# A change to a kernel

A Trainium2 kernel in Tile. Each change is traced through the code before it is run; then its result is given, and at the end why.

## The inputs

From the reference program:

~~~python
kernel_name = 'mk_gnn_resnorm_d1_gnn_r8_1e477b'
_drawn_inputs = setup_inputs
def setup_inputs(seed: int=0):
    np.random.seed(seed)
    _w = jnp.asarray
    def _rec_inputs():
        import jax
        import jax.numpy as jnp
        _gk = jax.random.key(seed)
        x = -8.776e-05 + 1 * jax.random.normal(jax.random.fold_in(_gk, 1), (1250, 512), jnp.float32)
        _s = jax.random.randint(jax.random.fold_in(_gk, 2), (10000,), 0, 1250, jnp.int32)
        _d = jax.random.randint(jax.random.fold_in(_gk, 3), (10000,), 0, 1250, jnp.int32)
        _loop = jnp.arange(1250, dtype=jnp.int32)
        src = jnp.concatenate([_s, _d, _loop])
        dst = jnp.concatenate([_d, _s, _loop])
        _o = jnp.argsort(dst, stable=True)
        src = src[_o]
        dst = dst[_o]
        return (x, src, dst)
    x, src, dst = _rec_inputs()
    def _L0_gnn_setup():
        import jax, jax.numpy as jnp
        import numpy as np
        N_NODES = 1250
        IN_F = 512
        OUT_F = 512
        N_EDGES = 20000
        GRID_SIZE = 5
        SPLINE_ORDER = 3
        ALPHA = 0.2
        def _grid():
            step = 2.0 / GRID_SIZE
            return jnp.arange(-SPLINE_ORDER, GRID_SIZE + SPLINE_ORDER + 1, dtype=jnp.float32) * step - 1.0
        def _b_splines(x, grid):
            x = x[..., None]
            bases = ((x >= grid[:-1]) & (x < grid[1:])).astype(x.dtype)
            for p in range(1, SPLINE_ORDER + 1):
                left = (x - grid[:-(p + 1)]) / (grid[p:-1] - grid[:-(p + 1)]) * bases[..., :-1]
                right = (grid[p + 1:] - x) / (grid[p + 1:] - grid[1:-p]) * bases[..., 1:]
                bases = left + right
            return bases
        key = jax.random.key(seed)
        k1, k2, k3, k4, k5, k6 = jax.random.split(key, 6)
        h = jax.random.normal(k1, (N_NODES, IN_F), dtype=jnp.float32)
        edge_index = jax.random.randint(k2, (2, N_EDGES), 0, N_NODES, dtype=jnp.int64)
        xav = float(np.sqrt(2.0 / (IN_F + OUT_F))) * 1.414
        W = jax.random.normal(k3, (IN_F, OUT_F), dtype=jnp.float32) * xav
        a = jax.random.normal(k4, (2 * OUT_F, 1), dtype=jnp.float32) * float(np.sqrt(2.0 / (2 * OUT_F + 1)))
        base_w = jax.random.normal(k5, (OUT_F, IN_F), dtype=jnp.float32) * xav
        n_coef = GRID_SIZE + SPLINE_ORDER
        spline_w = jax.random.normal(k6, (OUT_F, IN_F, n_coef), dtype=jnp.float32) * 0.1
        return {'h': h, 'W': W, 'a': a, 'base_w': base_w, 'spline_w': spline_w, 'edge_index': edge_index}
    _L0_gnn_all = _L0_gnn_setup()
    _L0_gnn_in = {k: v for k, v in _L0_gnn_all.items() if k in ('W', 'a', 'base_w', 'spline_w')}
    del _L0_gnn_all
    return {'x': x, 'src': src, 'dst': dst, 'L0_gnn_W': _L0_gnn_in['W'], 'L0_gnn_a': _L0_gnn_in['a'], 'L0_gnn_base_w': _L0_gnn_in['base_w'], 'L0_gnn_spline_w': _L0_gnn_in['spline_w']}
def setup_inputs(seed=0):
    import zlib
    import numpy as np
    out = dict(_drawn_inputs(seed))
    spreads = {}
    factors = {}
    for name, (base, spread) in spreads.items():
        noise = np.random.default_rng([zlib.crc32(name.encode()), seed]).standard_normal(out[name].shape)
        drawn = base * np.exp(spread * noise) if base else spread * noise
        out[name] = jnp.asarray(drawn.astype(out[name].dtype))
    for name, factor in factors.items():
        out[name] = (out[name] * factor).astype(out[name].dtype)
    return out
~~~

## The kernel

This version passes the check below. Parts that the changes do not touch are left out, as marked.

~~~python
import math
from contextlib import ExitStack
import concourse.bass as bass
import concourse.tile as tile
from concourse import mybir
from concourse.bass import ds
from concourse._compat import with_exitstack
FT = mybir.dt.float32
FR = mybir.dt.float32r
BF = mybir.dt.bfloat16
I32 = mybir.dt.int32
I16 = mybir.dt.int16
AF = mybir.ActivationFunctionType
OP = mybir.AluOpType
AX = mybir.AxisListType
PSUM = bass.MemoryType.PSUM
N = 1250
F = 512
E = 21250
NT = (E + 127) // 128
RC = (N + 127) // 128
FC = F // 128
WIN = 48
CB = 256
NB = (N + CB - 1) // CB
PAD_DST = 1 << 14
GROUPS = [[0, 1], [2, 3, 4, 5, 6, 7, 8, 9]]
PH1_DMA = True
BATCH = 12
def rows(q):
    return min(128, N - q * 128)
def win_base(t):
    c = (2 * t + 1) * 64 * N // E
    return max(0, min(N - WIN, c - WIN // 2))
@with_exitstack
def gat_kan(ctx: ExitStack, tc: tile.TileContext, x, xt, src, dst, wbase, wt, avec, wk, out):
# ... lines 37 to 42 left out
    with tc.If(rv < E):
        with tc.tile_pool(name="gen", bufs=1, space=bass.MemoryType.DRAM) as dp:
# ... lines 45 to 47 left out
def general_counts(tc, src, dst, cgen):
    nc = tc.nc
    with tc.tile_pool(name="gc", bufs=1) as cp, tc.tile_pool(name="gw", bufs=2) as wp, \
            tc.tile_pool(name="gp", bufs=1, space=PSUM) as pp:
        io = cp.tile([128, RC * 128], I32)
        nc.gpsimd.iota(io, pattern=[[1, RC * 128]], base=0, channel_multiplier=0)
# ... lines 54 to 58 left out
        for q0 in range(0, RC, 2):
            ps = [[pp.tile([128, 512], FT, name=f"gps{h}{b}") for b in range(3)] for h in range(2)]
# ... lines 61 to 64 left out
            with tc.For_i(0, NT, 1) as t:
# ... lines 66 to 68 left out
                fi = wp.tile([128, 2], FT)
                nc.vector.tensor_copy(fi, ii)
                ohr = wp.tile([128, 256], BF)
                nc.vector.tensor_scalar(ohr, iof[:, q0 * 128:q0 * 128 + 256], fi[:, 0:1], None, op0=OP.is_equal)
                ohc = wp.tile([128, N], BF)
                nc.vector.tensor_scalar(ohc, iof[:, :N], fi[:, 1:2], None, op0=OP.is_equal)
                for h in range(2):
                    for b, (c0, w) in enumerate(spans):
                        nc.tensor.matmul(ps[h][b][:, :w], ohr[:, h * 128:(h + 1) * 128], ohc[:, c0:c0 + w],
                                         start=False, stop=False, skip_group_check=True)
            for h in range(2):
                cs = wp.tile([128, N], FT, name="gcs")
# ... lines 81 to 86 stand in the diff
        self.x, self.xt, self.src, self.dst, self.wbase = x, xt, src, dst, wbase
        self.wt, self.avec, self.wk, self.out, self.cgen, self.flag = wt, avec, wk, out, cgen, flag
        self.sfx = "" if cgen is None else "_g"
        self.fast = cgen is None
    def pool(self, ctx, name, **kw):
        return ctx.enter_context(self.tc.tile_pool(name=name + self.sfx, reuse_waits="tile", **kw))
    def bank(self, i, name):
        return self.pp.tile([128, 512], FT, name=name, tag=f"b{i}")
    def run(self):
        with ExitStack() as ctx:
            self.ctx = ctx
            self.pp = self.pool(ctx, "psum", bufs=1, space=PSUM)
            self.cp = self.pool(ctx, "const", bufs=1)
            self.consts()
            with ExitStack() as c1:
                self.c1 = c1
                self.p1 = self.pool(c1, "ph1", bufs=1)
# ... lines 104 to 110 stand in the diff
                self.phase2()
    def consts(self):
        nc, cp = self.nc, self.cp
        self.tsh = cp.tile([128, N], FT, name="tsh")
        self.sp = cp.tile([128, RC], FT, name="sp")
        self.ident = cp.tile([128, 128], FT, name="ident")
        self.acc = cp.tile([128, 16], FT, name="acc")
        nc.gpsimd.memset(self.acc, 0.0)
        self.bias = cp.tile([128, 8], FT, name="bias")
        for i, v in enumerate([1.5, 0.5, -0.5, -1.5, -2.0, 2.0, 2.0 * math.sqrt(3.0), 1e-5]):
# ... lines 121 to 127 stand in the diff
    def load_head(self, hp, tp):
        nc = self.nc
        if self.fast:
            self.di = hp.tile([128, NT], I32, name="di")
            self.si = hp.tile([128, NT], I32, name="si")
            self.wb = hp.tile([128, NT], I32, name="wb")
            nc.sync.dma_start(self.di, self.dst)
            nc.scalar.dma_start(self.si, self.src)
            nc.sync.dma_start(self.wb, bass.AP(tensor=self.wbase.tensor, offset=self.wbase.offset,
                                               ap=[[0, 128], [1, NT]]))
        self.av = tp.tile([128, FC, 2], FT, name="av")
        nc.sync.dma_start(self.av, self.avec)
# ... lines 140 to 147 stand in the diff
            self.io = hp.tile([128, 64, 2], BF, name="io")
            nc.gpsimd.iota(self.io, pattern=[[2, 64], [1, 2]], base=0, channel_multiplier=0,
                           allow_small_or_imprecise_dtypes=True)
# ... lines 151 to 176 stand in the diff
        dup = [128, NT, 2]
        self.cw = hp.tile(dup, BF, name="cw")
        nc.vector.tensor_tensor(self.cw, di[:, :, None].to_broadcast(dup), wb[:, :, None].to_broadcast(dup),
                                OP.subtract)
        ri = hp.tile([128, NT], I32, name="ri")
        qi = hp.tile([128, NT], I32, name="qi")
        nc.vector.tensor_single_scalar(ri, si, 127, op=OP.bitwise_and)
        nc.vector.tensor_single_scalar(qi, si, 7, op=OP.logical_shift_right)
        self.rd = hp.tile(dup, BF, name="rd")
        nc.vector.tensor_copy(self.rd, ri[:, :, None].to_broadcast(dup))
        gf = hp.tile([128, NT], FT, name="gf")
        nc.vector.tensor_scalar(gf, qi, 5.0, None, op0=OP.is_ge)
        ex = hp.tile([128, NT], FT, name="ex")
        nc.vector.tensor_scalar(ex, qi, 4.0, 127.0, op0=OP.mult, op1=OP.add)
        nc.vector.scalar_tensor_tensor(ri, gf, -20.0, ex, op0=OP.mult, op1=OP.add)
        nc.vector.tensor_single_scalar(qi, ri, 23, op=OP.logical_shift_left)
        wq = qi.bitcast(FT)
        self.wg = hp.tile([128, NT, 2, 2], BF, name="wg")
        nc.vector.tensor_tensor(self.wg[:, :, 1, :], wq[:, :, None].to_broadcast(dup),
                                gf[:, :, None].to_broadcast(dup), OP.mult)
        nc.vector.tensor_tensor(self.wg[:, :, 0, :], wq[:, :, None].to_broadcast(dup), self.wg[:, :, 1, :],
# ... lines 198 to 203 stand in the diff
                             skip_group_check=True)
    def onehots(self, op, t0, nb):
# ... lines 206 to 221 stand in the diff
            while c < c0 + WIN:
                b = c // CB
                w = min(c0 + WIN, (b + 1) * CB) - c
                o = self.pc[b][:, :2 * CB].rearrange("p (g c) -> p g c", g=2)
# ... lines 226 to 231 stand in the diff
        nc = self.nc
        ws = self.bank(0, "ws")
        for k in range(FC):
            for o in range(FC):
                nc.tensor.matmul(ws[:, 2 * k:2 * k + 2], self.wts[:, o, k * 128:(k + 1) * 128], self.av[:, o],
                                 start=(o == 0), stop=(o == FC - 1))
        self.wa = tp.tile([128, FC, 2], FT, name="wa")
        nc.scalar.copy(self.wa.rearrange("p k j -> p (k j)"), ws[:, :2 * FC])
    def logits_st(self, tp):
        nc = self.nc
        st = self.bank(1, "st")
        for q in range(RC):
            R = rows(q)
# ... lines 245 to 249 left out
        R = rows(RC - 1)
        nc.scalar.copy(sv[:, :2 * RC - 2], st[:, :2 * RC - 2])
        nc.scalar.copy(sv[:R, 2 * RC - 2:], st[:R, 2 * RC - 2:2 * RC])
    def logits_t(self, tp):
        nc = self.nc
        mn = tp.tile([128, 5], FT, name="mn")
        tb = []
        for b, (q0, q1) in enumerate([(0, 4), (4, 8), (8, 10)]):
            t = self.bank([0, 2, 1][b], f"tb{b}")
            w = 0
            for q in range(q0, q1):
                R = rows(q)
# ... lines 262 to 266 left out
    def logits_shift(self, mn, tb):
# ... lines 268 to 276 left out
        R = rows(RC - 1)
        nc.vector.tensor_scalar(self.sp[:, :RC - 1], self.sv[:, :RC - 1, 0], mn[:, 3:4], None, op0=OP.add)
        nc.vector.tensor_scalar(self.sp[:R, RC - 1:], self.sv[:R, RC - 1, 0:1], mn[:R, 3:4], None, op0=OP.add)
    def counts(self, q):
        nc = self.nc
        R = rows(q)
        if not self.fast:
            C = self.CC[:, q % 2, :N].bitcast(FT)
            nc.sync.dma_start(C[:R], self.cgen[q, :R, :])
            return C
        g, d = divmod(q, 5)
        C = self.CC[:, q % 2]
        full = NB - 1
        nc.vector.tensor_scalar(C[:R, :full * CB].rearrange("p (b c) -> p b c", c=CB), self.pk[:R, :full, g, :],
                                4 * d, 15, op0=OP.logical_shift_right, op1=OP.bitwise_and)
        w = N - full * CB
# ... lines 293 to 332 stand in the diff
        if w < 256:
            self.nc.gpsimd.memset(self.ath[:, :, w:].bitcast(FT), 0.0)
            self.nc.gpsimd.memset(self.atl[:, :, w:].bitcast(FT), 0.0)
# ... lines 336 to 355 stand in the diff
        nc.scalar.copy(self.agg[g][:, fc, o:o + w], ps[:, :w])
    def weights(self, ip, by_dma):
        nc = self.nc
        wh = self.wp.tile([128, 2, F], FR, name="wh")
        wl = self.wp.tile([128, 2, F], FR, name="wl")
        if by_dma:
            nc.gpsimd.dma_start(wh, self.wk[ip])
            nc.scalar.activation(wl, wh.bitcast(FT), AF.Copy, scale=-1.0)
            nc.gpsimd.dma_start(wl, self.wk[ip], accum_op=OP.add)
        else:
            wf = self.wp.tile([128, 2, F], FT, name="wf")
            nc.sync.dma_start(wf, self.wk[ip])
            nc.scalar.copy(wh, wf)
            nc.vector.tensor_tensor(wl, wf, wh, OP.subtract)
        return wh, wl
    def f_temps(self, g, it):
        nc = self.nc
        fc, c, o, n, cap = it
        if c == 4:
            fs = []
            for j in range(2):
                s = self.cl.tile([128, cap], FT, name="a" if j else "a2")[:, :n]
                nc.scalar.activation(s, self.agg[g][:, fc + j, o:o + n], AF.Silu)
                fs.append((s, -6.0))
            return fs
        u = self.agg[g][:, fc, o:o + n]
        a = self.cl.tile([128, cap], FT, name="a")[:, :n]
        a2 = self.cl.tile([128, cap], FT, name="a2")[:, :n]
        v2 = self.cl.tile([128, cap], FT, name="v2")[:, :n]
        b = self.bias
        nc.scalar.activation(a, u, AF.Abs, scale=2.5, bias=b[:, c:c + 1])
        nc.scalar.activation(a, a, AF.Abs, bias=b[:, 4:5])
        nc.scalar.activation(a, a, AF.Relu, scale=-1.0, bias=b[:, 5:6])
# ... lines 389 to 421 stand in the diff
        r = slice((q - piece[0]) * 128, (q - piece[0]) * 128 + R)
        (fh, fl), (wh, wl) = f[j], w
        p = ps[:R, :]
        nc.tensor.matmul(p, fh[:, r], wh[:, j], start=first, stop=False)
        nc.tensor.matmul(p, fh[:, r], wl[:, j], start=False, stop=False)
        nc.tensor.matmul(p, fl[:, r], wh[:, j], start=False, stop=last)
    def residual(self, q, ps, y, st, xf):
        nc = self.nc
        R = rows(q)
        nc.vector.scalar_tensor_tensor(y[:R], ps[:R, :], -1.0 / 6.0, xf[:R], op0=OP.mult, op1=OP.add,
                                       accum_out=st[:R, 0:1])
    def norm(self, q, y, st, jk):
        nc = self.nc
        R = rows(q)
        nc.vector.tensor_single_scalar(st[:R, 1:2], st[:R, 0:1], -1.0 / F, op=OP.mult)
        nc.scalar.activation(jk[:R], y[:R], AF.Square, bias=st[:R, 1:2], accum_out=st[:R, 2:3])
        nc.scalar.activation(st[:R, 3:4], st[:R, 2:3], AF.Sqrt, bias=self.bias[:R, 7:8], scale=1.0 / F)
        nc.vector.reciprocal(st[:R, 3:4], st[:R, 3:4])
        nc.vector.tensor_tensor(st[:R, 2:3], st[:R, 1:2], st[:R, 3:4], OP.mult)
        nc.scalar.activation(y[:R], y[:R], AF.Identity, bias=st[:R, 2:3], scale=st[:R, 3:4])
        nc.sync.dma_start(self.out[q * 128:q * 128 + R, :], y[:R])
    def phase1(self):
        nc = self.nc
        G0 = GROUPS[0]
        ce = ExitStack()
# ... lines 447 to 457 stand in the diff
                TA = sum(1 for t in range(NT) if win_base(t) < 256)
# ... lines 459 to 477 stand in the diff
                    for g in range(2):
# ... lines 479 to 623 stand in the diff
        qs = GROUPS[1]
        pieces = [qs[:4], qs[4:]]
# ... lines 626 to 691 stand in the diff
        nc.vector.tensor_scalar(C[:, :4 * CB].rearrange("p (b c) -> p b c", c=CB), self.pk[:, :4, 0, :],
                                4 * q, 15, op0=OP.logical_shift_right, op1=OP.bitwise_and)
        nc.vector.tensor_scalar(C[:, 4 * CB:], self.pk[:, 4, 0, :N - 4 * CB],
                                4 * q, 15, op0=OP.logical_shift_right, op1=OP.bitwise_and)
        jk = self.ck.tile([128, N], BF, name="jk")
        nc.scalar.activation(jk, C, AF.Identity, accum_out=acc[:, q:q + 1])
        nq = self.ck.tile([128, N], BF, name="nq")
        nc.vector.scalar_tensor_tensor(nq, C, 1.0, self.sym[:, q, :N], op0=OP.mult, op1=OP.not_equal,
                                       accum_out=acc[:, 10 + q:11 + q])
    def total(self):
        nc, acc = self.nc, self.acc
        tot = self.cp.tile([128, 2], FT, name="tot")
# ... lines 704 to 713 left out
def layout(x, src, dst, L0_gnn_W, L0_gnn_a, L0_gnn_base_w, L0_gnn_spline_w):
# ... lines 715 to 719 left out
    W = np.asarray(L0_gnn_W)
# ... lines 721 to 724 left out
    for fc in range(FC):
# ... lines 726 to 733 left out
def kernel(**inputs):
# ... lines 735 to 741 left out
    for name, a in layout(**inputs).items():
        a = _np.ascontiguousarray(a)
        arrays[f"in_{name}_dram"] = a
        args.append(nc.dram_tensor(f"in_{name}_dram", a.shape, _mybir.dt.from_np(a.dtype), kind="ExternalInput").ap())
    for i, (shape, dtype) in enumerate(_OUTS):
        dt = _mybir.dt.from_np(_np.dtype(dtype))
        args.append(nc.dram_tensor(f"out_{i}_dram", shape, dt, kind="ExternalOutput").ap())
# ... lines 749 to 752 left out
~~~

## The check

Each version is built for the chip and then run in the instruction-level simulator with its race detector on. The run must end, and the outputs must be finite and agree with the reference within bounds. A version can fail by a data race, a semaphore race, a deadlock, NaN or inf, wrong values, a read of memory that it has not written, or a refusal by the build. The simulator fills memory that was never written with NaN and refuses most reads of bytes that still belong to an earlier tile. Tile gives a tile its slot at its first write; tiles of one tag take their slots in the order in which the code first writes them, while other ready work may be reordered; a deadlock over slots is found when the kernel is built.

## Change 1, to the kernel above

~~~diff
--- before.py
+++ after.py
@@ -81,6 +81,9 @@
                 for b, (c0, w) in enumerate(spans):
                     nc.vector.tensor_copy(cs[:, c0:c0 + w], ps[h][b][:, :w])
                 nc.sync.dma_start(cgen[q0 + h], cs)
+def drain(g):
+    for _ in g:
+        pass
 class Kernel:
     def __init__(self, tc, x, xt, src, dst, wbase, wt, avec, wk, out, cgen, flag):
         self.tc, self.nc = tc, tc.nc
@@ -104,7 +107,7 @@
                 self.phase1()
             with ExitStack() as c2:
                 self.cl = self.pool(c2, "cls2", bufs=3)
-                self.fp = self.pool(c2, "feat2", bufs=2)
+                self.fp = self.pool(c2, "feat2", bufs=5)
                 self.wp = self.pool(c2, "wts2", bufs=3)
                 self.lp = self.pool(c2, "ln", bufs=3)
                 self.ck = self.pool(c2, "chk", bufs=1)
@@ -121,7 +124,7 @@
             nc.gpsimd.memset(self.bias[:, i:i + 1], v)
         if self.fast:
             self.pk = cp.tile([128, NB, 2, CB], I32, name="pk")
-            self.sym = cp.tile([128, 2, RC * 128], BF, name="sym")
+            self.sym = cp.tile([128, 2, RC * 128], mybir.dt.uint8, name="sym")
         self.agg = [cp.tile([128, FC, 256], FT, name="agg0"), None]
         self.y0 = [cp.tile([128, F], FT, name=f"y0{i}") for i in GROUPS[0]]
         self.s0 = [cp.tile([128, 4], FT, name=f"s0{i}") for i in GROUPS[0]]
@@ -140,8 +143,9 @@
         self.wts = tp.tile([128, FC, F], FT, name="wts")
         nc.sync.dma_start(self.wts, self.wt.rearrange("(k p) i -> p k i", p=128))
         self.xts = tp.tile([128, FC, N], FT, name="xts")
-        for k in range(FC):
-            nc.sync.dma_start(self.xts[:, k], self.xt[k * 128:(k + 1) * 128, :])
+        xr = self.xt.rearrange("(k p) n -> p k n", p=128)
+        for c0, c1 in ((0, 640), (640, N)):
+            nc.sync.dma_start(self.xts[:, :, c0:c1], xr[:, :, c0:c1])
         jp = tp.tile([128, 128], I32, name="jp")
         nc.gpsimd.iota(jp, pattern=[[1, 128]], base=0, channel_multiplier=-1)
         if self.fast:
@@ -151,26 +155,27 @@
             self.zt = hp.tile([128, 512], BF, name="zt")
             nc.gpsimd.memset(self.zt, 0.0)
         nc.vector.tensor_scalar(self.ident, jp, 0.0, None, op0=OP.is_equal)
-    def load_h(self, p1):
-        nc = self.nc
-        self.hh = p1.tile([128, RC, F], FR, name="hh")
-        self.hl = p1.tile([128, RC, F], FR, name="hl")
+    def load_h(self):
+        nc = self.nc
+        self.hh = self.p1.tile([128, RC, F], FR, name="hh")
+        self.hl = self.p1.tile([128, RC, F], FR, name="hl")
         tick = self.cp.tile([1, 1], FT, name="tick")
         nc.gpsimd.tensor_copy(tick, self.xts[0:1, FC - 1, N - 1:N])
-        parts = [(0, 3), (3, 6), (6, 9), (9, 10)]
-        def ap(c0, c1):
+        self.hparts = []
+        for c0, c1 in ((0, 3), (3, 6), (6, 9), (9, 10)):
             if c1 == RC:
-                return self.x[c0 * 128:N, :], rows(RC - 1)
-            return self.x[c0 * 128:c1 * 128, :].rearrange("(c p) f -> p c f", p=128), 128
-        def dst(t, c0, c1, R):
-            return t[:R, c0] if c1 == RC else t[:R, c0:c1]
-        for c0, c1 in parts:
-            s, R = ap(c0, c1)
-            nc.gpsimd.dma_start(dst(self.hh, c0, c1, R), s)
-        for c0, c1 in parts:
-            s, R = ap(c0, c1)
-            nc.scalar.activation(dst(self.hl, c0, c1, R), dst(self.hh, c0, c1, R).bitcast(FT), AF.Copy, scale=-1.0)
-            nc.gpsimd.dma_start(dst(self.hl, c0, c1, R), s, accum_op=OP.add)
+                s, R = self.x[c0 * 128:N, :], rows(RC - 1)
+                h, l = self.hh[:R, c0], self.hl[:R, c0]
+            else:
+                s = self.x[c0 * 128:c1 * 128, :].rearrange("(c p) f -> p c f", p=128)
+                h, l = self.hh[:, c0:c1], self.hl[:, c0:c1]
+            nc.gpsimd.dma_start(h, s)
+            self.hparts.append((s, h, l))
+    def load_hl(self):
+        nc = self.nc
+        for s, h, l in self.hparts:
+            nc.scalar.activation(l, h.bitcast(FT), AF.Copy, scale=-1.0)
+            nc.gpsimd.dma_start(l, s, accum_op=OP.add)
     def prep_edges(self, hp):
         nc = self.nc
         di, si, wb = self.di, self.si, self.wb
@@ -198,6 +203,7 @@
                                 OP.subtract)
     def count_banks(self):
         nc = self.nc
+        self.kept = []
         self.pc = [self.bank(3 + b, f"pc{b}") for b in range(NB)]
         for b in range(NB):
             nc.tensor.matmul(self.pc[b][:, :2 * CB], self.zt[:, :128], self.zt[:, :2 * CB], start=True, stop=False,
@@ -206,16 +212,19 @@
         nc = self.nc
         io = self.io
         h = WIN // 2
+        ohc = op.tile([128, BATCH, h, 2], BF, name="ohc")
+        nc.vector.tensor_tensor(ohc[:, :nb], io[:, None, :h].to_broadcast([128, nb, h, 2]),
+                                self.cw[:, t0:t0 + nb, None, :].to_broadcast([128, nb, h, 2]), OP.is_equal)
+        yield 0.4
         ohr = op.tile([128, BATCH, 64, 2], BF, name="ohr")
         nc.vector.tensor_tensor(ohr[:, :nb], io[:, None].to_broadcast([128, nb, 64, 2]),
                                 self.rd[:, t0:t0 + nb, None, :].to_broadcast([128, nb, 64, 2]), OP.is_equal)
-        ohc = op.tile([128, BATCH, h, 2], BF, name="ohc")
-        nc.vector.tensor_tensor(ohc[:, :nb], io[:, None, :h].to_broadcast([128, nb, h, 2]),
-                                self.cw[:, t0:t0 + nb, None, :].to_broadcast([128, nb, h, 2]), OP.is_equal)
+        yield 0.9
         rhs = op.tile([128, BATCH, 2, WIN], BF, name="rhs")
         for g in range(2):
             nc.vector.tensor_tensor(rhs[:, :nb, g].rearrange("p t (j k) -> p t j k", k=2), ohc[:, :nb],
                                     self.wg[:, t0:t0 + nb, g, None, :].to_broadcast([128, nb, h, 2]), OP.mult)
+            yield 0.4
         for i in range(nb):
             c0 = win_base(t0 + i)
             c = c0
@@ -226,6 +235,10 @@
                 nc.tensor.matmul(o[:, :, c - b * CB:c - b * CB + w], ohr[:, i].rearrange("p j k -> p (j k)"),
                                  rhs[:, i, :, c - c0:c - c0 + w], start=False, stop=False, skip_group_check=True)
                 c += w
+        for b in range(NB):
+            if b not in self.kept and all(win_base(t) >= (b + 1) * CB for t in range(t0 + nb, NT)):
+                self.keep_bank(b)
+                self.kept.append(b)
     def keep_bank(self, b):
         self.nc.scalar.copy(self.pk[:, b].rearrange("p g c -> p (g c)"), self.pc[b][:, :2 * CB])
     def logits_w(self, tp):
@@ -293,40 +306,45 @@
         nc.vector.tensor_scalar(C[:R, full * CB:N], self.pk[:R, full, g, :w],
                                 4 * d, 15, op0=OP.logical_shift_right, op1=OP.bitwise_and)
         return C
-    def soft_a(self, q, C):
+    def soft_tm(self, q, C):
         nc = self.nc
         R = rows(q)
         Z = self.sm.tile([128, N], FT, name="Z")
         nc.vector.scalar_tensor_tensor(Z[:R], C[:R, :N], 1.0, self.tsh[:R], op0=OP.min, op1=OP.mult)
         return Z
-    def soft_b(self, q, C, Z):
-        nc = self.nc
+    def soft_max(self, q, Z):
         R = rows(q)
         mz = self.sm.tile([128, 4], FT, name="mz")
-        nc.vector.tensor_scalar(Z[:R], Z[:R], self.sp[:R, q:q + 1], None, op0=OP.add, op1=OP.max,
-                                accum_out=mz[:R, 0:1])
+        self.nc.vector.tensor_scalar(Z[:R], Z[:R], self.sp[:R, q:q + 1], None, op0=OP.add, op1=OP.max,
+                                     accum_out=mz[:R, 0:1])
+        return mz
+    def soft_exp(self, q, Z, mz):
+        nc = self.nc
+        R = rows(q)
         nc.vector.tensor_single_scalar(mz[:R, 1:2], mz[:R, 0:1], -0.2, op=OP.mult)
+        nc.vector.scalar_tensor_tensor(Z[:R], Z[:R], 0.2, Z[:R], op0=OP.mult, op1=OP.max)
         nc.vector.scalar_tensor_tensor(mz[:R, 1:2], mz[:R, 0:1], -1.0, mz[:R, 1:2], op0=OP.mult, op1=OP.min)
-        return mz
-    def soft_c(self, q, C, Z, mz):
-        nc = self.nc
-        R = rows(q)
-        nc.vector.scalar_tensor_tensor(Z[:R], Z[:R], 0.2, Z[:R], op0=OP.mult, op1=OP.max)
         nc.scalar.activation(Z[:R], Z[:R], AF.Exp, bias=mz[:R, 1:2])
-    def soft_d(self, q, C, Z, mz):
-        nc = self.nc
-        R = rows(q)
-        A = self.p1.tile([128, RC * 128], FT, name="A")
+    def soft_a(self, q, C, Z, mz):
+        nc = self.nc
+        R = rows(q)
+        A = self.sm.tile([128, RC * 128], FT, name="A")
         nc.gpsimd.memset(A[:, N:], 0.0)
         nc.vector.scalar_tensor_tensor(A[:R, :N], C[:R, :N], 1.0, Z[:R], op0=OP.mult, op1=OP.mult,
                                        accum_out=mz[:R, 2:3])
-        nc.vector.tensor_single_scalar(mz[:R, 3:4], mz[:R, 2:3], 0.5, op=OP.max)
-        nc.vector.reciprocal(mz[:R, 3:4], mz[:R, 3:4])
-        dg = self.sm.tile([128, 128], FT, name="dg")
-        nc.vector.tensor_scalar(dg[:R, :R], self.ident[:R, :R], mz[:R, 3:4], None, op0=OP.mult)
         if self.fast and q >= len(GROUPS[0]):
             nc.scalar.activation(Z[:R], C[:R, :N], AF.Identity, accum_out=self.acc[:R, q:q + 1])
-        return A, dg
+        return A
+    def soft_den(self, q, mz):
+        nc = self.nc
+        R = rows(q)
+        nc.vector.tensor_single_scalar(mz[:R, 3:4], mz[:R, 2:3], 0.5, op=OP.max)
+        yield 0.1
+        nc.vector.reciprocal(mz[:R, 3:4], mz[:R, 3:4])
+        yield 0.1
+        self.dg = self.sm.tile([128, 128], FT, name="dg")
+        nc.vector.tensor_scalar(self.dg[:R, :R], self.ident[:R, :R], mz[:R, 3:4], None, op0=OP.mult)
+        yield 0.2
     def at_tiles(self, w):
         self.ath = self.sm.tile([128, RC, 256], FR, name="ath")
         self.atl = self.sm.tile([128, RC, 256], FR, name="atl")
@@ -336,20 +354,24 @@
     def trans(self, q, A, dg, off, banks):
         nc = self.nc
         R = rows(q)
+        los = []
         for i, (b0, b1) in enumerate(((0, 4), (4, 8), (8, 10))):
             tr = self.bank(banks[i % len(banks)], "tr").rearrange("p (b r) -> p b r", b=4)
             for b in range(b0, b1):
                 nc.tensor.matmul(tr[:, b - b0, :R], A[:R, b * 128:(b + 1) * 128], dg[:R, :R], start=True, stop=True)
             hi = self.ath[:, b0:b1, off:off + R]
             nc.scalar.copy(hi, tr[:, :b1 - b0, :R])
-            nc.vector.tensor_tensor(self.atl[:, b0:b1, off:off + R], tr[:, :b1 - b0, :R], hi, OP.subtract)
-    def aggregate(self, g, q0, w, fc, bank):
+            los.append((self.atl[:, b0:b1, off:off + R], tr[:, :b1 - b0, :R], hi))
+        return los
+    def trans_lo(self, lo):
+        self.nc.vector.tensor_tensor(lo[0], lo[1], lo[2], OP.subtract)
+    def aggregate(self, g, q0, w, fc, bank, ath, atl):
         nc = self.nc
         ps = self.bank(bank, "ag")
         l = slice(fc * 128, (fc + 1) * 128)
         for cb in range(RC):
             K = rows(cb)
-            for i, (h, a) in enumerate([(self.hh, self.ath), (self.hl, self.ath), (self.hh, self.atl)]):
+            for i, (h, a) in enumerate([(self.hh, ath), (self.hl, ath), (self.hh, atl)]):
                 nc.tensor.matmul(ps[:, :256], h[:K, cb, l], a[:K, cb, :],
                                  start=(cb == 0 and i == 0), stop=(cb == RC - 1 and i == 2))
         o = (q0 - GROUPS[g][0]) * 128
@@ -389,33 +411,73 @@
         nc.scalar.activation(a2, a, AF.Square)
         nc.scalar.activation(v2, a, AF.Square, scale=-math.sqrt(3.0), bias=b[:, 6:7])
         return u, a, a2, v2
-    def f_chain(self, it, t):
+    def f_chain(self, it, t, res):
         nc = self.nc
         fc, c, o, n, cap = it
+        d = n / 1000 + 0.1
         if c == 4:
-            return t
+            res += t
+            return
         u, a, a2, v2 = t
         f1 = self.cl.tile([128, cap], FT, name="f1")[:, :n]
         nc.vector.scalar_tensor_tensor(a2, a2, -1.0, a, op0=OP.mult, op1=OP.mult)
+        yield d
         nc.vector.tensor_tensor(v2, v2, a, OP.mult)
+        yield d
         nc.vector.scalar_tensor_tensor(v2, v2, 4.0, a2, op0=OP.subtract, op1=OP.max)
+        yield d
         nc.vector.scalar_tensor_tensor(f1, u, (c + 4) * 0.4 - 2.2, v2, op0=OP.is_ge, op1=OP.mult)
+        yield d
         nc.vector.tensor_tensor(v2, v2, f1, OP.subtract)
-        return [(v2, 1.0), (f1, 1.0)]
-    def f_split(self, it, fs):
-        nc = self.nc
+        yield d
+        res += [(v2, 1.0), (f1, 1.0)]
+    def f_hi(self, it, fs):
         fc, c, o, n, cap = it
         res = []
         for j, (f, scl) in enumerate(fs):
             fh = self.fp.tile([128, cap], FR, name=f"fh{j}")[:, :n]
             fl = self.fp.tile([128, cap], FR, name=f"fl{j}")[:, :n]
-            nc.scalar.activation(fh, f, AF.Copy, scale=scl)
+            self.nc.scalar.activation(fh, f, AF.Copy, scale=scl)
+            res.append((fh, fl))
+        return res
+    def f_lo(self, it, fs, res):
+        nc = self.nc
+        for (f, scl), (fh, fl) in zip(fs, res):
             if scl == 1.0:
                 nc.vector.tensor_tensor(fl, f, fh, OP.subtract)
             else:
                 nc.vector.scalar_tensor_tensor(fl, f, scl, fh, op0=OP.mult, op1=OP.subtract)
-            res.append((fh, fl))
-        return res
+            yield it[3] / 1000 + 0.1
+    def features(self, g, items, weights, multiply):
+        n = len(items)
+        T = {0: self.f_temps(g, items[0])}
+        prev = None
+        weights(0)
+        for i in range(n + 1):
+            if i + 1 < n:
+                T[i + 1] = self.f_temps(g, items[i + 1])
+            fs = []
+            ch = self.f_chain(items[i], T.pop(i), fs) if i < n else iter(())
+            lo = self.f_lo(*prev[1:]) if prev else iter(())
+            seq = [ch, ch, lo, ch, lo, ch, ch]
+            for k in seq:
+                for y in [next(k, None)]:
+                    if y is not None:
+                        yield y
+                if k is lo and prev is not None:
+                    prev[0] -= 1
+                    if prev[0] == 0:
+                        for y in ch:
+                            yield y
+                        multiply(i - 1, prev[3])
+                        weights(i + 1)
+                        prev = None
+                        lo = None
+            for y in ch:
+                yield y
+            if i < n:
+                res = self.f_hi(items[i], fs)
+                prev = [2, items[i], fs, res]
     def products(self, ps, piece, q, f, w, j, first, last):
         nc = self.nc
         R = rows(q)
@@ -447,11 +509,11 @@
         self.CC = self.p1.tile([128, 2, RC * 128], I32, name="CC")
         hp = self.pool(ce, "head", bufs=1, side="right")
         op = self.pool(ce, "oh", bufs=2, side="right")
-        cA = []
         with ExitStack() as ct:
             tp = self.pool(ct, "logit", bufs=1, side="right")
             self.load_head(hp, tp)
-            self.load_h(self.p1)
+            self.load_h()
+            bA, bB = [], []
             if self.fast:
                 self.prep_edges(hp)
                 self.count_banks()
@@ -459,19 +521,14 @@
                 bA = [(t, min(BATCH, TA - t)) for t in range(0, TA, BATCH)]
                 bB = [(t, min(BATCH, NT - t)) for t in range(TA, NT, BATCH)]
             self.logits_w(tp)
-            if self.fast:
-                for t0, nb in bA[:2]:
-                    self.onehots(op, t0, nb)
+            for b in bA:
+                drain(self.onehots(op, *b))
             self.logits_st(tp)
             mn, tb = self.logits_t(tp)
-            if self.fast:
-                for t0, nb in bA[2:]:
-                    self.onehots(op, t0, nb)
             self.logits_shift(mn, tb)
             if self.fast:
                 p0 = hp.tile([128, 2, CB], FT, name="p0")
                 nc.scalar.copy(p0.rearrange("p g c -> p (g c)"), self.pc[0])
-                self.keep_bank(0)
                 pt = self.bank(0, "pt")
                 pt4 = pt.rearrange("p (k g r) -> p k g r", k=2, g=2)
                 for k in range(2):
@@ -479,145 +536,128 @@
                         nc.tensor.transpose(pt4[:, k, g], p0[:, g, k * 128:(k + 1) * 128], self.ident)
                 pti = hp.tile([128, 2, 2, 128], I32, name="pti")
                 nc.scalar.copy(pti.rearrange("p k g r -> p (k g r)"), pt)
-                self.onehots(op, *bB.pop(0))
                 C2 = self.CC.rearrange("p k (q r) -> p k q r", r=128)
                 for q in range(RC):
                     g, d = divmod(q, 5)
                     nc.vector.tensor_scalar(C2[:, :, q, :], pti[:, :, g, :], 4 * d, 15, op0=OP.logical_shift_right,
                                             op1=OP.bitwise_and)
-                for k in range(2):
-                    nc.scalar.copy(self.sym[:, k], C2[:, k].rearrange("p q r -> p (q r)"))
-                Cs = [C2[:, k].rearrange("p q r -> p (q r)") for k in range(2)]
+                Cs = [self.CC[:, k] for k in range(2)]
             else:
                 Cs = [self.counts(q) for q in G0]
-                bB = []
+            self.load_hl()
         self.sm = self.pool(self.c1, "sm", bufs=2)
         self.cl = self.pool(self.c1, "cls1", bufs=3)
         self.fp = self.pool(self.c1, "feat1", bufs=2)
-        self.wp = self.pool(self.c1, "wts1", bufs=2)
-        Zs = [self.soft_a(0, Cs[0])]
-        mzs = [self.soft_b(0, Cs[0], Zs[0])]
-        self.soft_c(0, Cs[0], Zs[0], mzs[0])
-        Zs.append(self.soft_a(1, Cs[1]))
-        mzs.append(self.soft_b(1, Cs[1], Zs[1]))
-        A0 = self.soft_d(0, Cs[0], Zs[0], mzs[0])
-        self.soft_c(1, Cs[1], Zs[1], mzs[1])
+        self.wp = self.pool(self.c1, "wts1", bufs=3)
+        Zs = [self.soft_tm(q, Cs[q]) for q in G0]
+        mzs = [self.soft_max(q, Zs[q]) for q in G0]
+        for q in G0:
+            self.soft_exp(q, Zs[q], mzs[q])
         self.at_tiles(256)
-        self.trans(0, *A0, 0, [1, 2])
-        if bB:
-            self.onehots(op, *bB.pop(0))
-        A1 = self.soft_d(1, Cs[1], Zs[1], mzs[1])
-        self.trans(1, *A1, 128, [1, 2])
+        los = []
+        for q in G0:
+            A = self.soft_a(q, Cs[q], Zs[q], mzs[q])
+            drain(self.soft_den(q, mzs[q]))
+            los.append(self.trans(q, A, self.dg, q * 128, [[0, 1, 2], [3, 0, 1]][q]))
+        if self.fast:
+            for k in range(2):
+                nc.scalar.copy(self.sym[:, k], self.CC[:, k])
+        for l in los:
+            for lo in l:
+                self.trans_lo(lo)
         for fc in range(FC):
-            self.aggregate(0, 0, 256, fc, [0, 1][fc % 2])
+            self.aggregate(0, 0, 256, fc, [3, 0][fc % 2], self.ath, self.atl)
         pairs = [(fc, c) for fc in range(FC) for c in range(4)] + [(0, 4), (2, 4)]
         items = [(fc, c, 0, 256, 256) for fc, c in pairs]
         NP = len(items)
-        st = {"W": {}, "T": {}, "F": {}, "S": {}}
-        ps = [self.bank(2, "kan0"), self.bank(1, "kan1")]
-        def W(i):
-            if i < NP:
-                st["W"][i] = self.weights(i, PH1_DMA)
-        def T(i):
-            if i < NP:
-                st["T"][i] = self.f_temps(0, items[i])
-        def CH(i):
-            if i < NP:
-                st["F"][i] = self.f_chain(items[i], st["T"].pop(i))
-        def SP(i):
-            if i < NP:
-                st["S"][i] = self.f_split(items[i], st["F"].pop(i))
-        def MM(i):
-            f, w = st["S"].pop(i), st["W"].pop(i)
+        Ws = {}
+        ps = [self.bank(1, "kan0"), self.bank(2, "kan1")]
+        def weights(i):
+            for k in (i, i + 1):
+                if k < NP and k not in Ws:
+                    Ws[k] = self.weights(k, PH1_DMA)
+        def multiply(i, f):
+            w = Ws[i]
             for j in range(2):
                 for q in G0:
                     self.products(ps[q], G0, q, f, w, j, i == 0 and j == 0, i == NP - 1 and j == 1)
-        self.kp = 0
-        def pair_a():
-            i = self.kp
-            if i >= NP:
-                return
-            T(i + 1)
-            CH(i)
-        def pair_b():
-            i = self.kp
-            if i >= NP:
-                return
-            SP(i)
-            W(i + 1)
-            MM(i)
-            self.kp += 1
-        W(0)
-        T(0)
-        nbB = len(bB)
-        done = 0
-        while bB:
-            t0, nb = bB.pop(0)
-            self.onehots(op, t0, nb)
-            done += 1
-            last = t0 + nb - 1
-            for b in range(1, NB):
-                if (b not in cA) and (not bB or all(win_base(t) >= (b + 1) * CB for t in range(last + 1, NT))):
-                    self.keep_bank(b)
-                    cA.append(b)
-            if done % 3 != 0:
-                pair_a()
-                pair_b()
+        feat = self.features(0, items, weights, multiply)
+        def hots():
+            for b in bB:
+                yield from self.onehots(op, *b)
+        def both(a, b, lead, ratio):
+            ta, tb = 0.0, lead
+            for y in a:
+                ta += y
+                while tb < ta * ratio:
+                    y = next(b, None)
+                    if y is None:
+                        tb = 1e9
+                        break
+                    tb += y
+        both(hots(), feat, 5.0, 1.0)
         ce.close()
         n1 = sum(rows(q) for q in GROUPS[1])
         self.agg[1] = self.pool(self.ctx, "agg", bufs=1, side="right").tile([128, FC, n1], FT, name="agg1")
         qs = GROUPS[1]
-        subs = [qs[i:i + 2] for i in range(0, len(qs), 2)]
-        left = max(1, NP - 2 - self.kp)
-        per = left / (len(qs) - 0.5)
-        want = 0.0
         pend = []
-        Cn = self.counts(qs[0])
-        Zn = self.soft_a(qs[0], Cn)
-        agb = [5, 6]
-        trb = [3, 4]
-        nag = 0
-        def run_pend(k):
-            nonlocal nag
-            for _ in range(min(k, len(pend))):
-                g, q0, w, fc, ath, atl = pend.pop(0)
-                keep = self.ath, self.atl
-                self.ath, self.atl = ath, atl
-                self.aggregate(g, q0, w, fc, agb[nag % 2])
-                self.ath, self.atl = keep
-                nag += 1
-        for sub in subs:
-            w = sum(rows(q) for q in sub)
-            for k, q in enumerate(sub):
-                C, Z = Cn, Zn
-                want += per
-                mz = self.soft_b(q, C, Z)
-                self.soft_c(q, C, Z, mz)
-                go = self.kp + 1 <= want
-                if go:
-                    pair_a()
-                if q + 1 < RC:
-                    Cn = self.counts(q + 1)
-                    Zn = self.soft_a(q + 1, Cn)
-                A = self.soft_d(q, C, Z, mz)
-                if go:
-                    pair_b()
-                run_pend(1)
-                if k == 0:
-                    self.at_tiles(w)
-                self.trans(q, *A, k * 128, trb)
-                while self.kp + 1 <= want:
-                    pair_a()
-                    pair_b()
-                run_pend(1)
-            pend += [(1, sub[0], w, fc, self.ath, self.atl) for fc in range(FC)]
-        while pend or self.kp < NP:
-            if self.kp < NP:
-                pair_a()
-                pair_b()
-            run_pend(1)
+        agb = [5, 6, 0]
+        self.nag = 0
+        def pop(k):
+            for _ in range(k):
+                if pend:
+                    self.aggregate(*pend[0][:4], agb[self.nag % 3], *pend[0][4:])
+                    self.nag += 1
+                    pend.pop(0)
+        def soft():
+            C = self.counts(qs[0])
+            yield 0.8
+            Z = self.soft_tm(qs[0], C)
+            yield 1.4
+            los = []
+            for k, q in enumerate(qs):
+                mz = self.soft_max(q, Z)
+                yield 1.4
+                pop(1)
+                self.soft_exp(q, Z, mz)
+                yield 1.6
+                for lo in los:
+                    self.trans_lo(lo)
+                    yield 0.5
+                if k % 2 == 0:
+                    if k:
+                        sub = qs[k - 2:k]
+                        w = sum(rows(r) for r in sub)
+                        pend.extend([(1, sub[0], w, fc, self.ath, self.atl) for fc in range(FC)])
+                    self.at_tiles(sum(rows(r) for r in qs[k:k + 2]))
+                pop(1)
+                if k + 1 < len(qs):
+                    C1 = self.counts(qs[k + 1])
+                    yield 0.8
+                    Z1 = self.soft_tm(qs[k + 1], C1)
+                    yield 1.4
+                A = self.soft_a(q, C, Z, mz)
+                yield 1.4
+                pop(1)
+                yield from self.soft_den(q, mz)
+                los = self.trans(q, A, self.dg, (k % 2) * 128, [3, 4, 7])
+                if k + 1 < len(qs):
+                    C, Z = C1, Z1
+            for lo in los:
+                self.trans_lo(lo)
+                yield 0.5
+            sub = qs[-2:]
+            w = sum(rows(r) for r in sub)
+            pend.extend([(1, sub[0], w, fc, self.ath, self.atl) for fc in range(FC)])
+        both(soft(), feat, 0.0, 0.35)
+        k = 0
+        for y in feat:
+            k += 1
+            if k % 4 == 0:
+                pop(1)
+        pop(FC)
         for i, q in enumerate(G0):
-            nc.sync.dma_start(self.y0[i], self.x[q * 128:(q + 1) * 128, :])
+            nc.gpsimd.dma_start(self.y0[i], self.x[q * 128:(q + 1) * 128, :])
             self.residual(q, ps[i], self.y0[i], self.s0[i], self.y0[i])
     def phase2(self):
         nc = self.nc
@@ -626,66 +666,53 @@
         q0 = qs[0]
         pairs = [(fc, c) for fc in range(FC) for c in range(4)] + [(0, 4), (2, 4)]
         NP = len(pairs)
+        order = []
+        for ip in range(NP - 2):
+            order += [(ip, p) for p in range(2)]
+        order += [(NP - 2, 0), (NP - 1, 0), (NP - 2, 1), (NP - 1, 1)]
+        NI = len(order)
+        ps = {q: self.bank([3, 4, 7, 5, 6, 0, 1, 2][i], f"kq{q}") for i, q in enumerate(qs)}
+        Ws, hold = {}, {}
         items = []
-        for ip in range(NP - 2):
-            items += [(ip, p) for p in range(2)]
-        items += [(NP - 2, 0), (NP - 1, 0), (NP - 2, 1), (NP - 1, 1)]
-        NI = len(items)
-        ps = {q: self.bank([5, 6, 3, 4, 7, 0, 2, 1][i], f"kq{q}") for i, q in enumerate(qs)}
-        Ws, Ts, Fs, Ss = {}, {}, {}, {}
-        def spec(i):
-            ip, p = items[i]
+        for ip, p in order:
             fc, c = pairs[ip]
-            n = sum(rows(q) for q in pieces[p])
-            return fc, c, (pieces[p][0] - q0) * 128, n, 512
-        def W(ip):
-            if ip < NP and ip not in Ws:
-                Ws[ip] = self.weights(ip, False)
-        def T(i):
-            if i < NI:
-                Ts[i] = self.f_temps(1, spec(i))
-        def CH(i):
-            if i < NI:
-                Fs[i] = self.f_chain(spec(i), Ts.pop(i))
-        W(0)
-        W(1)
-        T(0)
-        T(1)
-        CH(0)
-        for i in range(NI):
-            T(i + 2)
-            CH(i + 1)
-            Ss[i] = self.f_split(spec(i), Fs.pop(i))
-            ip, p = items[i]
+            items.append((fc, c, (pieces[p][0] - q0) * 128, sum(rows(q) for q in pieces[p]), 512))
+        def weights(i):
+            if i >= NI:
+                return
+            for k in (order[i][0], order[i][0] + 1):
+                if k < NP and k not in Ws:
+                    Ws[k] = self.weights(k, False)
+        def multiply(i, f):
+            ip, p = order[i]
             if i < NI - 4:
-                for q in pieces[p]:
-                    for j in range(2):
-                        self.products(ps[q], pieces[p], q, Ss[i], Ws[ip], j, ip == 0 and j == 0, False)
-                if p == 1:
-                    W(ip + 2)
-                Ss.pop(i)
-            elif ip == NP - 1:
-                for q in pieces[p]:
-                    for k in (i - 1, i):
-                        for j in range(2):
-                            self.products(ps[q], pieces[p], q, Ss[k], Ws[items[k][0]], j, False,
-                                          k == i and j == 1)
-                    if p == 0 and q == pieces[0][0]:
-                        for k, q1 in enumerate(GROUPS[0]):
-                            jk = self.lp.tile([128, F], FT, name="jk")
-                            self.norm(q1, self.y0[k], self.s0[k], jk)
-                    R = rows(q)
-                    xf = self.lp.tile([128, F], FT, name="xf")
-                    nc.sync.dma_start(xf[:R], self.x[q * 128:q * 128 + R, :])
-                    y = self.lp.tile([128, F], FT, name="y")
-                    s = self.lp.tile([128, 4], FT, name="s")
-                    self.residual(q, ps[q], y, s, xf)
-                    jk = self.lp.tile([128, F], FT, name="jk")
-                    self.norm(q, y, s, jk)
+                for j in range(2):
+                    for q in pieces[p]:
+                        self.products(ps[q], pieces[p], q, f, Ws[ip], j, ip == 0 and j == 0, False)
+            else:
+                hold[i] = f
             if self.fast and i in (8, 12):
                 self.verify(0 if i == 8 else 1)
             if self.fast and i == 16:
                 self.total()
+        drain(self.features(1, items, weights, multiply))
+        for k, q in enumerate(GROUPS[0]):
+            jk = self.lp.tile([128, F], FT, name="jk")
+            self.norm(q, self.y0[k], self.s0[k], jk)
+        for p in range(2):
+            for q in pieces[p]:
+                for i in (NI - 4 + 2 * p, NI - 3 + 2 * p):
+                    for j in range(2):
+                        self.products(ps[q], pieces[p], q, hold[i], Ws[order[i][0]], j, False,
+                                      i % 2 == 1 and j == 1)
+                R = rows(q)
+                xf = self.lp.tile([128, F], FT, name="xf")
+                nc.sync.dma_start(xf[:R], self.x[q * 128:q * 128 + R, :])
+                y = self.lp.tile([128, F], FT, name="y")
+                s = self.lp.tile([128, 4], FT, name="s")
+                self.residual(q, ps[q], y, s, xf)
+                jk = self.lp.tile([128, F], FT, name="jk")
+                self.norm(q, y, s, jk)
     def verify(self, q):
         nc, acc = self.nc, self.acc
         C = self.ck.tile([128, N], I32, name="C")
~~~

### Trace

1. Hunks in order.
- `drain` added.
- `feat2` goes from bufs=2 to 5; `sym` from BF to uint8.
- `xts` is loaded by two column-split DMAs.
- `load_h` splits into `load_h` and `load_hl`.
- `onehots` becomes a generator and keeps banks through `self.kept`.
- Softmax is split; `A` moves from `p1` to `sm`; `trans` returns deferred `los`.
- `f_chain`, `f_lo` and `features` are generators.
- Phase 1: `wts1` bufs 3, new banks, `both`, `soft`, `pop`; y0 DMAs move to gpsimd.
- Phase 2: new bank list, `hold`, and `norm` of group 0 after the features.

2. Does `xts` get all its bytes? `xr` is `p k n`. Columns 0..640 and 640..1250 for all four k cover the tile. The partition is dim 0 on both sides. `tick` reads column 1249 of k=3, written by the second DMA under the same tile name. Covered.

3. `load_hl` takes its pieces from `self.hparts`. For (9,10), R=98 and `self.hl[:98, 9]` matches `x[1152:1250]`. The ACT write of -hh precedes the accumulating DMA on the same tile, so Tile waits on it. Accumulate and cast are issued from gpsimd, as the Trainium skill's page "DMA: Bandwidth & Descriptors" demands. `aggregate` comes later.

4. Which banks does `onehots` keep, and when? `win_base(t) < 256` needs (2t+1)*3.76-24 < 256, so TA is about 37 and bA has four batches. After the last of them every t>=37 has a window base of at least 256, so bank 0 is kept there, and `p0` copies pc[0] afterwards. Later windows never touch bank 0. On the last bB batch `range(NT, NT)` is empty, so every remaining bank is kept. `kept` is set in `count_banks` before first use. The general path has empty bA and bB, and its `hots()` yields nothing.

5. Do deferred `los` deadlock on banks? q=0 uses 0,1,2 and q=1 uses 3,0,1, each tag with one slot. The second matmul group of q=1 needs b0, whose old `tr` is last read by `trans_lo`, written later in the code. That subtract needs only the q=0 matmul and `nc.scalar.copy(hi, ...)`; it writes `atl`, first tile of its tag. It depends on nothing from q=1. DVE work written before it (`soft_a`, `soft_den` of q=1) uses second slots of A, dg and mz, also independent. So the blocked matmul waits on ready work that may be moved ahead, and no cycle exists. Bank 3 waits for both pc[0] readers, which are earlier.

6. Later phase 1 banks: kan0 and kan1 take 1 and 2, soft's `trans` takes 3,4,7, and `agb` is 5,6,0. Group-0 aggregates use 3 and 0. pc1..pc4 (banks 4..7) are read out by `keep_bank` before `soft` starts, since `both` exhausts `hots`. In soft, iteration k drains the `los` of k-1 before `trans(k)`. No tag has two live tiles that need each other.

7. `features`, by hand. i=0: T[1] is made, the chain runs, `f_hi(0)`. i=1: T[2], two chain steps, `f_lo` first half, one chain step, second half; prev[0] reaches 0; the chain is exhausted; `multiply(0)`, `weights(2)`, then `f_hi(1)`. i=n: the chain is empty, both lo steps run, `multiply(n-1)`. With c==4, the first `next` runs `res += t`, which extends the caller's list. `v2` has items i-1, i, i+1 live: three slots suffice. `fh` and `fl` in phase 1 need at most two.

8. Weight slots. Phase 1: after `multiply(0)`, weights 2 and 3 are made while 1 is live; 3 takes the slot of 0. Three suffice. Phase 2: i=1 makes 1 and 2 while 0 is needed by item 1; 3 arrives at i=3, after item 1 was multiplied. At i=31, 17 takes the slot of 14, finished at i=30. The last ones, 16 and 17, stay.

9. `hold`: NI=36, items 32..35. `multiply(31)` comes before `f_hi(32)`, so four of five fp slots are held. The tail uses 32,33 for p=0 and 34,35 for p=1, which are (16,p),(17,p). Stop falls on i=33 or 35 with j=1. Start falls on ip=0, j=0 for each q's own bank. Sums complete.

10. Are all aggregates issued? Batches of four are appended at k=2, 4, 6 and the end. Between appends there are six pops, so each batch empties before the next and the two `ath` slots hold. The last four go by `pop(FC)` at the latest. The last pair has w=226, so `at_tiles` clears columns 226..255 of both tiles.

11. `CC` lifetime: `sym` copies read CC[:,0] and CC[:,1] in full (1280 columns, all written through C2) before `counts(2)` overwrites. Values are 0..15, exact in uint8. `verify` compares int32 C with uint8 `sym` in fp32; the Trainium skill's "VectorE: DVE Perf Modes" says integers are converted, exact below 2^24. Equal values stay equal.

12. SBUF peak, head and oh still open, with 32-byte padding:
- const: 5024+64+512+64+32+10240+2560+4096+4096+64+96 = 26848
- p1: 20480*2+10240 = 51200
- sm: 10048+64+10240+1024+20480+20480 = 62336
- cls1 12288, feat1 8192, wts1 24576
- head: 2016+256+1024+672+1344+672+1344+1344+2048+2048 = 12768
- oh: (3072+1152+2304)*2 = 13056

With 32 bytes for `flag` the total is 211296. The limit, by the skill's SBUF page, is 224-16 = about 208 KiB. Free: about 1,500 bytes. `sv` is allocated in left-out lines; at 80 bytes it would still fit in const. With bf16 `sym` the sum would have been 213856, over the limit; uint8 brings it under. `agg1` (15904) replaces 25824 after `ce.close()`.

13. Phase 2 sum: about 27K const, 16K agg1, 24K cls2, 40K feat2, 36K wts2, 18K ln, 10K chk; far below. kq banks 1 and 2 are taken by the last two q after `residual` reads kan0 and kan1.

14. Other operands: in `soft_a`, the accumulating ACT overwrites Z after DVE read it, same tile, ordered. Z(k) and Z(k+1) fill two slots; the write of Z(k+1) waits on Z(k-1), finished by then. `mz` likewise. The gpsimd y0 DMA needs no cast and is followed by `residual` on the same tile.

15. Weighing: no fault was reached. The riskiest new access is the q=1 `tr` tile on bank 0 while the q=0 subtract is still to come; it closes because `trans_lo` reads only `lo[1]` and `lo[2]`, both ready, and the DVE work written before it is independent of q=1's matmuls. Second is the margin of about 1,500 bytes. The forecast is a pass.

Verdict before the run: it passes the check (chance of passing: 80 in 100).

### Result

The version passed the check.

## Why change 1 passed

A near version deadlocked:

~~~text
DeadlockException: Deadlock detected!
Tile A_396 (needed by I-397, InstMemset from kernel.py::332) is waiting for a slot of tag 'A' (without tag= or offset=, a tile's tag is its name) of pool 'ph1' (bufs=1); all of that tag's slots are held by A_373.
Tile tr_392 (needed by I-393, InstMatmult from kernel.py::361) is waiting for a slot of tag 'b1' of pool 'psum' (bufs=1); all of that tag's slots are held by tr_380.
If the tiles on a line above must be live at the same time, raise bufs= for their tag or give some of them another tag.
  line 776, in kernel: with _tile.TileContext(nc) as tc:
~~~

From that version to this one:

~~~diff
--- before.py
+++ after.py
@@ -125,5 +125,5 @@
         if self.fast:
             self.pk = cp.tile([128, NB, 2, CB], I32, name="pk")
-            self.sym = cp.tile([128, 2, RC * 128], BF, name="sym")
+            self.sym = cp.tile([128, 2, RC * 128], mybir.dt.uint8, name="sym")
         self.agg = [cp.tile([128, FC, 256], FT, name="agg0"), None]
         self.y0 = [cp.tile([128, F], FT, name=f"y0{i}") for i in GROUPS[0]]
@@ -329,5 +329,5 @@
         nc = self.nc
         R = rows(q)
-        A = self.p1.tile([128, RC * 128], FT, name="A")
+        A = self.sm.tile([128, RC * 128], FT, name="A")
         nc.gpsimd.memset(A[:, N:], 0.0)
         nc.vector.scalar_tensor_tensor(A[:R, :N], C[:R, :N], 1.0, Z[:R], op0=OP.mult, op1=OP.mult,
@@ -457,5 +457,4 @@
             if i + 1 < n:
                 T[i + 1] = self.f_temps(g, items[i + 1])
-            weights(i + 1)
             fs = []
             ch = self.f_chain(items[i], T.pop(i), fs) if i < n else iter(())
@@ -472,4 +471,5 @@
                             yield y
                         multiply(i - 1, prev[3])
+                        weights(i + 1)
                         prev = None
                         lo = None
@@ -559,5 +559,5 @@
             A = self.soft_a(q, Cs[q], Zs[q], mzs[q])
             drain(self.soft_den(q, mzs[q]))
-            los.append(self.trans(q, A, self.dg, q * 128, [[1, 2], [0, 1]][q] if self.fast else [1, 2]))
+            los.append(self.trans(q, A, self.dg, q * 128, [[0, 1, 2], [3, 0, 1]][q]))
         if self.fast:
             for k in range(2):
@@ -567,5 +567,5 @@
                 self.trans_lo(lo)
         for fc in range(FC):
-            self.aggregate(0, 0, 256, fc, [0, 2][fc % 2], self.ath, self.atl)
+            self.aggregate(0, 0, 256, fc, [3, 0][fc % 2], self.ath, self.atl)
         pairs = [(fc, c) for fc in range(FC) for c in range(4)] + [(0, 4), (2, 4)]
         items = [(fc, c, 0, 256, 256) for fc, c in pairs]
~~~

The break was easiest in group 0's softmax. `trans` returns its subtracts in `los`, and `self.trans_lo(lo)` is written only after both q. Now `[[0, 1, 2], [3, 0, 1]][q]` gives q=0 three separate banks, so all its matmuls run without any `trans_lo`. `A = self.sm.tile(...)`, bufs=2, lets q=1's `soft_a` proceed. The q=1 matmul on bank 0 does wait for a q=0 subtract, but nothing ahead of that subtract on the vector engine needs the matmul.

The near version used `[1, 2]`, so q=0's third `tr` wanted b1 again: tr_392 waits for tr_380. Its A was in `ph1`, bufs=1: A_396 waits for A_373, which is likely q=0's A, still needed by the blocked third group. tr_380 is freed by a `trans_lo` written behind q=1's `soft_a`, which needs A_396. That closes the cycle, and the build did not hoist the subtract. The rule comes from the message and the code's order. Either hunk alone likely breaks the cycle (not run). The second A costs 5120 bytes. uint8 `sym` returns 2560, without which the trace's sum of 213856 exceeds about 208 KiB.

On a chip. No chip run of this version is shown, and a pass in the simulator leaves that open.

The trace in hindsight. The forecast was right. Step 5 decided it: q=1's vector work "uses second slots of A, dg and mz, also independent". Its further reason, that the subtract "may be moved ahead", was a guess and is not needed; the near run shows an equally ready subtract stuck behind a blocked `soft_a`. Step 8 is false in phase 2: "i=1 makes 1 and 2". `weights(0)` already made 0 and 1, so i=1 makes only 2; three slots still suffice. Step 10's "six pops" holds between the appends at k=2, 4 and 6; between k=6 and the end there are five, still enough for a batch of four. Step 12's sum recounts to 211296, with about 1,500 bytes free; `sv` rested on left-out lines, and the pass settles that doubt. The pass also settles the bank reuse of step 6 and the held tiles of step 9.

To carry over. When a change defers the last reader of a PSUM tile past the next iteration's work, list what that reader's engine must issue first, and check that none of it needs a slot held by the matmuls waiting for that bank.
